# Gated relational graph convolution, then masked graph attention, over 64 graphs

A Trainium2 kernel in raw Bass, and a series of changes to it. Each change is traced through the code, then its result is given.

Sixty-four graphs are processed in 16 groups of four, and `steps` runs every compute engine through a software pipeline whose ages `a` to `e` hold five consecutive groups. TensorE forms the gated products, transposes and attention products in eight PSUM banks, ScalarE does the tanh, exp and several copies out of PSUM, VectorE does the masks, maxima and layer statistics, and GPSIMD does the small normalisation arithmetic and the final scaling into `out_sb`. SP loads groups into rings of four slots and stores results, while many intermediates have two halves. Counting semaphores order the engines: most waits are for `done`, the group's number plus one, and some buffer reuse is ordered only through longer chains of such waits. If any relation number exceeds 1, a second section computes the extra relation messages and runs the pipeline again.

## The inputs

The reference program's inputs, by name, type and shape:

~~~text
x: float32 [64, 128, 128]
adj: int32 [64, 128, 128]
nodemask: float32 [64, 128]
L0_gnn_W_fwd: float32 [128, 128]
L0_gnn_W_bwd: float32 [128, 128]
L0_gnn_W_loop: float32 [128, 128]
L0_gnn_Wg_fwd: float32 [128, 128]
L0_gnn_Wg_bwd: float32 [128, 128]
L0_gnn_Wg_loop: float32 [128, 128]
L0_gnn_b_fwd: float32 [39, 128]
L0_gnn_b_bwd: float32 [39, 128]
L0_gnn_b_loop: float32 [1, 128]
L0_gnn_bg_fwd: float32 [39, 128]
L0_gnn_bg_bwd: float32 [39, 128]
L0_gnn_bg_loop: float32 [1, 128]
L1_gnn_W: float32 [128, 128]
L1_gnn_a: float32 [256]
~~~

## The kernel

This version passes the check below.

~~~python
import concourse.bass as bass
from concourse import mybir
from contextlib import ExitStack
F32 = mybir.dt.float32
BF16 = mybir.dt.bfloat16
I32 = mybir.dt.int32
ALU = mybir.AluOpType
ACT = mybir.ActivationFunctionType
X_AXIS = mybir.AxisListType.X
B, N, D = 64, 128, 128
G = 4
GROUPS = B // G
RING = 4
AGES = 5
RELATIONS = 39
EPS = 1e-5
SLOPE = 0.2
MASKED = -2.0 ** 126
FLOOR = -1e30
WARM_PRODUCTS = 8
PARTS = 3
TERMS = PARTS * G * 2
class Group:
    def __init__(self, quad, offset, live=True):
        self.quad, self.offset, self.live = quad, offset, live
        self.slot = offset % RING
        self.half = offset % 2
        self.done = RING * quad + offset + 1
        self.loads = 16 * (quad + offset // RING + 1)
        self.stores = 16 * (2 * quad + offset // 2 + 2)
    def back(self, n):
        return Group(self.quad, self.offset - n)
def steps(engine, quad0, body, after_first=None):
    def step(quad, j, k):
        groups = []
        for age in range(AGES):
            live = k is None or 0 <= k - age < GROUPS
            groups.append(Group(quad, j - age, live))
        body(*groups)
    for k in range(RING):
        step(quad0, k, k)
        if k == 0 and after_first:
            after_first()
    with engine.Fori(quad0 + 1, quad0 + GROUPS // RING) as quad:
        for j in range(RING):
            step(quad, j, None)
    for j in range(AGES - 1):
        step(quad0 + GROUPS // RING, j, GROUPS + j)
def wait_reuse(engine, semaphore, count):
    if not isinstance(count, int) or count > 0:
        engine.wait_ge(semaphore, count)
def gnn_kernel(nc, x_both, adj, loop_weights, loop_biases, w_dir, wT_dir, wgT_dir, rel_bias, att_weights,
               selectors, out):
    extra_dram = nc.dram_tensor("relation_messages", [N, B, D], F32, kind="Internal").ap()
    ctx = ExitStack()
    with ctx:
        def sb(name, shape, dt=F32):
            return ctx.enter_context(nc.sbuf_tensor(name, shape, dt))
        def sem(name):
            return ctx.enter_context(nc.semaphore(name))
        x_sb = sb("x_sb", [128, RING, 2, G, 128])
        adj_sb = sb("adj_sb", [N, RING, G, N], I32)
        extra_sb = sb("extra_sb", [N, RING, G, D])
        gate_sb = sb("gate_sb", [N, 2, G, D])
        vals_sb = sb("vals_sb", [N, 2, G, D])
        one_sb = sb("one_sb", [N, 2, G, N])
        zero_sb = sb("zero_sb", [N, RING, G, N], BF16)
        sum_sb = sb("sum_sb", [N, 2, G, D])
        y_sb = sb("y_sb", [N, RING, G, D])
        stats1 = sb("stats1", [N, 2, G, 6])
        mv1 = sb("mv1", [N, 2, G, 2])
        norm1 = sb("norm1", [N, RING, 2, G])
        yT_sb = sb("yT_sb", [D, 2, G, N])
        wh_sb = sb("wh_sb", [N, RING, G, D + 2])
        parts_sb = sb("parts_sb", [N, 2, PARTS, G, 2], BF16)
        rest_sb = sb("rest_sb", [N, 2, G, 2])
        rows_sb = sb("rows_sb", [TERMS, 2, N], BF16)
        slope_sb = sb("slope_sb", [N, 2, G, N])
        logit_sb = sb("logit_sb", [N, 2, G, N])
        rowmax = sb("rowmax", [N, 2, G])
        negmax = sb("negmax", [N, 2, G])
        e_sb = sb("e_sb", [N, 2, G, N])
        rowsum = sb("rowsum", [N, 2, G])
        safesum = sb("safesum", [N, 2, G])
        y_scale = sb("y_scale", [N, 2, G])
        eT_sb = sb("eT_sb", [N, 2, G, N])
        z_sb = sb("z_sb", [N, 2, G, D])
        stats2 = sb("stats2", [N, 2, G, 6])
        mv2 = sb("mv2", [N, 2, G, 2])
        norm2 = sb("norm2", [N, 2, 5, G])
        out_sb = sb("out_sb", [N, 2, G, D])
        adj_over = sb("adj_over", [N, 2, G, N])
        adj_sum = sb("adj_sum", [N, 2])
        adj_total = sb("adj_total", [N, 1])
        adj_high = sb("adj_high", [N, 1])
        flag_sb = sb("flag_sb", [1, 1], I32)
        ident_bf = sb("ident_bf", [128, 128], BF16)
        masked_ident = sb("masked_ident", [128, 128], BF16)
        sel_f = sb("sel_f", [TERMS, 2, G, N])
        sel = sb("sel", [TERMS, 2, G, N], BF16)
        ones_f = sb("ones_f", [128, 1])
        ones_bf = sb("ones_bf", [128, 128], BF16)
        zeros_f = sb("zeros_f", [128, 128])
        zero_cols = sb("zero_cols", [N, G, 2])
        neg_one = sb("neg_one", [N, 1])
        act_warm = sb("act_warm", [N, 1])
        neg_half = sb("neg_half", [N, G])
        eps_sb = sb("eps_sb", [N, G])
        loop_in = sb("loop_in", [D, 3 * D])
        whg = sb("whg", [D, 2 * D])
        att_in = sb("att_in", [D, 4 * D + 4])
        w1u = sb("w1u", [D, D + 2])
        wdir_sb = sb("wdir_sb", [D, 2, D])
        wgTdir_sb = sb("wgTdir_sb", [D, 2, D])
        whg_dir = sb("whg_dir", [D, 2, 2 * D])
        bias_in = sb("bias_in", [128, 2 * D])
        bias_rest = sb("bias_rest", [128, 2 * D])
        bias_part = sb("bias_part", [128, PARTS, 2 * D], BF16)
        bias_bf = sb("bias_bf", [128, 2, 2 * D], BF16)
        rel_adj = sb("rel_adj", [N, N], I32)
        rel_xT = sb("rel_xT", [D, N])
        rel_adjf = sb("rel_adjf", [N, N])
        rel_adjT = sb("rel_adjT", [N, N])
        rel_hg = sb("rel_hg", [N, 2, 2 * D])
        rel_rows = sb("rel_rows", [N, 2, 2 * D])
        rel_pre = sb("rel_pre", [N, 2, 2 * D])
        rel_gate = sb("rel_gate", [N, 2, D])
        rel_mask = sb("rel_mask", [N, 2, N])
        rel_vals = sb("rel_vals", [N, 2, D])
        rel_id = sb("rel_id", [N, 1])
        rel_out = sb("rel_out", [N, D])
        w_sb, wgT_sb, wT_sb = (loop_in[:, i * D:(i + 1) * D] for i in range(3))
        ident, centre_sb, watt_sb = (att_in[:, i * D:(i + 1) * D] for i in range(3))
        a_sb = att_in[:, 3 * D:3 * D + 2]
        w1u_raw = att_in[:, 3 * D + 2:4 * D + 4]
        def bank(name, free=(512,), dt=F32):
            return ctx.enter_context(nc.psum_tensor(name, [128, *free], dt))
        ps_t0 = bank("ps_t0", (G, 128))
        ps_t1 = bank("ps_t1", (G, 128))
        ps_hg = [bank(f"ps_hg{i}", (2, 256)) for i in range(2)]
        ps_o = bank("ps_o", (G, 128))
        ps_w0 = bank("ps_w0")
        ps_w1 = bank("ps_w1")
        ps_m = bank("ps_m", (G, 128))
        wh_ps = [t[:, 0:2 * (D + 2)].rearrange("p (b d) -> p b d", b=2) for t in (ps_w0, ps_w1)]
        rows_ps = ps_w0[0:TERMS, 384:448].bitcast(BF16)
        logit_ps = ps_w1[:, :].rearrange("p (b d) -> p b d", b=G)
        s_x = [sem(f"x_in{i}") for i in range(RING)]
        s_adj = [sem(f"adj_in{i}") for i in range(RING)]
        s_extra = [sem(f"extra_in{i}") for i in range(RING)]
        s_stored = [sem(f"stored{i}") for i in range(2)]
        s_w0, s_w1 = sem("loop_weights_in"), sem("loop_biases_in")
        s_w2, s_w3 = sem("attention_weights_in"), sem("selectors_in")
        names = ("hg_ready0 hg_ready1 gate_ready0 gate_ready1 vals0_ready vals_ready one_ready zero_ready over_ready total_ready "
                 "o_ready sum_ready y_ready stats1_ready mv1_ready var1_ready rstd1_ready "
                 "yT_ready yT_copied wh_ready0 wh_ready1 wh_copied hi_ready rest_ready mid_ready parts_ready "
                 "rows_ready rows_copied logit_ready slope_ready lrelu_ready rowmax_ready negmax_ready e_ready eT_ready "
                 "eT_copied m_ready safesum_ready y_scale_ready square_ready eps_ready z_ready stats2_ready mv2_ready negmean2_ready var2_ready "
                 "rstd2_ready out_ready")
        s = {name: sem(name) for name in names.split()}
        s_const = sem("constants_ready")
        s_setup_pe = sem("setup_products")
        s_setup_dve = sem("setup_copies")
        s_flag = sem("flag_steps")
        s_dir_in, s_dir_pe, s_dir_dve = sem("dir_weights_in"), sem("dir_products"), sem("dir_copies")
        s_rel_in, s_rel_rows, s_rel_store = sem("rel_in"), sem("rel_rows_in"), sem("rel_stored")
        s_rel_pe, s_rel_dve, s_rel_act = sem("rel_products"), sem("rel_vector"), sem("rel_gates")
        REL_PE = RELATIONS + 5
        REL_DVE = 4 * RELATIONS + 4
        LOOP_COPIES = 8
        block = ctx.enter_context(nc.Block())
        @block.sync
        def _(sp):
            QUADS = GROUPS // RING
            def load(g, first):
                wait_reuse(sp, s["vals_ready"], g.back(RING).done)
                wait_reuse(sp, s["y_ready"], g.back(RING).done)
                wait_reuse(sp, s["zero_ready"], g.back(RING).done)
                wait_reuse(sp, s["one_ready"], g.back(RING).done)
                wait_reuse(sp, s["over_ready"], g.back(RING).done)
                at = RING * (g.quad - first) + g.offset
                sp.dma_start(x_sb[:, g.slot].rearrange("p t b n -> p (t b n)"), x_both[:, bass.ds(at, 1), :])\
                    .then_inc(s_x[g.slot], 16)
                sp.dma_start(adj_sb[:, g.slot], adj[:, bass.ds(at * G, G), :]).then_inc(s_adj[g.slot], 16)
                if first:
                    sp.dma_start(extra_sb[:, g.slot], extra_dram[:, bass.ds(at * G, G), :])\
                        .then_inc(s_extra[g.slot], 16)
            def store(g, first):
                at = RING * (g.quad - first) + g.offset
                sp.wait_ge(s["out_ready"], g.done)
                sp.dma_start(out[:, bass.ds(at * G, G), :], out_sb[:, g.half]).then_inc(s_stored[g.half], 16)
            def run(first):
                load(Group(first, 0), first)
                load(Group(first, 1), first)
                for j in range(RING):
                    load(Group(first, j + 2), first)
                with sp.Fori(first + 1, first + QUADS - 1) as quad:
                    for j in range(RING):
                        load(Group(quad, j + 2), first)
                        store(Group(quad, j - RING), first)
                last = first + QUADS - 1
                for j in range(RING):
                    if j < 2:
                        load(Group(last, j + 2), first)
                    store(Group(last, j - RING), first)
                for j in range(RING):
                    store(Group(last, j), first)
                end = Group(last, RING - 1)
                for g in (end.back(1), end):
                    sp.wait_ge(s_stored[g.half], g.stores)
            for half in s_stored:
                sp.sem_inc(half, 16)
            sp.dma_start(loop_in[:, :], loop_weights).then_inc(s_w0, 16)
            run(0)
            sp.wait_ge(s_flag, 4)
            some = sp.value_load(flag_sb[0:1, 0:1], min_val=0, max_val=N)
            with sp.If(some > 0):
                sp.dma_start(wdir_sb[:, :, :], w_dir).then_inc(s_dir_in, 16)
                sp.dma_start(wgTdir_sb[:, :, :], wgT_dir).then_inc(s_dir_in, 16)
                sp.dma_start(whg_dir[:, :, 0:D], wT_dir).then_inc(s_dir_in, 16)
                with sp.Fori(0, B) as b:
                    group, graph = b // G, b % G
                    wait_reuse(sp, s_rel_store, 16 * b)
                    sp.dma_start(rel_xT[:, :], x_both[:, bass.ds(group, 1), bass.ds(graph * N + G * D, N)])\
                        .then_inc(s_rel_in, 16)
                    sp.dma_start(rel_adj[:, :], adj[:, bass.ds(b, 1), :]).then_inc(s_rel_in, 16)
                    with sp.Fori(0, RELATIONS) as r:
                        sp.wait_ge(s_rel_act, RELATIONS * b + r)
                        sp.wait_ge(s_rel_pe, REL_PE * b + r + 4)
                        sp.dma_start(rel_rows[:, :, :].rearrange("p a d -> p (a d)"),
                                     rel_bias[bass.ds(r, 1), :].broadcast_to([128, 4 * D]))\
                            .then_inc(s_rel_rows, 16)
                    sp.wait_ge(s_rel_dve, REL_DVE * (b + 1))
                    sp.dma_start(extra_dram[:, bass.ds(b, 1), :], rel_out[:, :]).then_inc(s_rel_store, 16)
                sp.wait_ge(s_rel_store, 16 * B)
                run(QUADS)
        @block.tensor
        def _(pe):
            pe.wait_ge(s_const, 4)
            for i in range(WARM_PRODUCTS):
                nc.tensor.matmul(ps_m[:, :, :], ones_bf[:, :], ones_bf[:, :].unsqueeze(1).broadcast_to([128, G, 128]),
                                 start=True, stop=True)
            pe.wait_ge(s_w0, 16)
            nc.tensor.matmul(ps_o[:, 0, :], w_sb, wgT_sb, start=True, stop=True).then_inc(s_setup_pe, 1)
            pe.wait_ge(s_setup_dve, LOOP_COPIES)
            def attention_weights():
                pe.wait_ge(s_w2, 16)
                nc.tensor.matmul(ps_m[:, 0, 0:2], watt_sb, a_sb, start=True, stop=True).then_inc(s_setup_pe, 1)
                pe.wait_ge(s_setup_dve, LOOP_COPIES + 2)
                nc.tensor.matmul(ps_m[:, 1:3, :].rearrange("p a b -> p (a b)")[:, 0:D + 2], centre_sb, w1u_raw,
                                 start=True, stop=True).then_inc(s_setup_pe, 1)
                pe.wait_ge(s_setup_dve, LOOP_COPIES + 3)
            def h_g(a, p):
                nc.tensor.matmul(ps_hg[p][:, :, :], ones_bf[0:96, :], bias_bf[0:96, :, :], start=True, stop=False)
                for i in range(2):
                    last = nc.tensor.matmul(ps_hg[p][:, i, :], x_sb[:, a.slot, 1, 2 * p + i, :], whg[:, :],
                                            start=False, stop=(i == 1))
                last.then_inc(s[f"hg_ready{p}"], 1)
            def body(a, b, c, d, e):
                if a.live:
                    pe.wait_ge(s_x[a.slot], a.loads)
                    wait_reuse(pe, s["vals0_ready"], b.done)
                    h_g(a, 0)
                if b.live:
                    pe.wait_ge(s["one_ready"], b.done)
                    pe.wait_ge(s["vals_ready"], b.done)
                    wait_reuse(pe, s["y_ready"], c.done)
                    for i in range(G):
                        last = nc.tensor.matmul(ps_o[:, i, :], one_sb[:, b.half, i, :], vals_sb[:, b.half, i, :],
                                                start=True, stop=True)
                    last.then_inc(s["o_ready"], 1)
                if c.live:
                    pe.wait_ge(s["parts_ready"], c.done)
                    pe.wait_ge(s["wh_copied"], c.done)
                    nc.tensor.transpose(rows_ps, parts_sb[:, c.half].rearrange("n p b t -> n (p b t)"),
                                        ident_bf[:, :]).then_inc(s["rows_ready"], 1)
                if d.live:
                    pe.wait_ge(s["e_ready"], d.done)
                    wait_reuse(pe, s["eT_copied"], e.done)
                    for i in range(G):
                        last = nc.tensor.transpose(ps_t1[:, i, :], e_sb[:, d.half, i, :], ident)
                    last.then_inc(s["eT_ready"], 1)
                if c.live:
                    pe.wait_ge(s["zero_ready"], c.done)
                    pe.wait_ge(s["rows_copied"], c.done)
                    nc.tensor.matmul(logit_ps, masked_ident[:, :], zero_sb[:, c.slot], start=True, stop=False)
                    nc.tensor.matmul(logit_ps, rows_sb[:, c.half, :], sel[:, 0], start=False, stop=False)
                    for i in range(G):
                        last = nc.tensor.matmul(logit_ps[:, i, :], sel[:, 1, i, :], rows_sb[:, c.half, :],
                                                start=False, stop=(i == G - 1))
                    last.then_inc(s["logit_ready"], 1)
                if b.live:
                    pe.wait_ge(s["y_ready"], b.done)
                    wait_reuse(pe, s["yT_copied"], c.done)
                    for i in range(G):
                        last = nc.tensor.transpose(ps_t0[:, i, :], y_sb[:, b.slot, i, :], ident)
                    last.then_inc(s["yT_ready"], 1)
                if d.live:
                    pe.wait_ge(s["eT_copied"], d.done)
                    wait_reuse(pe, s["z_ready"], e.done)
                    for i in range(G):
                        last = nc.tensor.matmul(ps_m[:, i, :], eT_sb[:, d.half, i, :], wh_sb[:, d.slot, i, 0:D],
                                                start=True, stop=True)
                    last.then_inc(s["m_ready"], 1)
                if a.live:
                    h_g(a, 1)
                if b.live:
                    pe.wait_ge(s["yT_copied"], b.done)
                    wait_reuse(pe, s["rows_copied"], c.done)
                    for p in range(2):
                        if p == 1:
                            wait_reuse(pe, s["lrelu_ready"], c.done)
                        for i in range(2):
                            last = nc.tensor.matmul(wh_ps[p][:, i, :], yT_sb[:, b.half, 2 * p + i, :], w1u[:, :],
                                                    start=True, stop=True)
                        last.then_inc(s[f"wh_ready{p}"], 1)
            steps(pe, 0, body, attention_weights)
            pe.wait_ge(s_flag, 2)
            pe.wait_ge(s["yT_copied"], GROUPS)
            nc.tensor.matmul(ps_t0[0:1, 0, 0:1], adj_high[:, :], ones_f[:, :], start=True, stop=True)\
                .then_inc(s_flag, 1)
            pe.wait_ge(s_flag, 4)
            some = pe.value_load(flag_sb[0:1, 0:1], min_val=0, max_val=N)
            with pe.If(some > 0):
                pe.wait_ge(s_dir_in, 48)
                for i in range(2):
                    last = nc.tensor.matmul(ps_o[:, i, :], wdir_sb[:, i, :], wgTdir_sb[:, i, :], start=True, stop=True)
                last.then_inc(s_dir_pe, 1)
                pe.wait_ge(s_dir_dve, 1)
                with pe.Fori(0, B) as b:
                    pe.wait_ge(s_rel_in, 32 * b + 32)
                    pe.wait_ge(s_rel_dve, REL_DVE * b + 1)
                    nc.tensor.transpose(ps_t1[:, 0, :], rel_adjf[:, :], ident).then_inc(s_rel_pe, 1)
                    for i in range(2):
                        nc.tensor.matmul(ps_hg[i][:, 0, :], rel_xT[:, :], whg_dir[:, i, :], start=True, stop=True)\
                            .then_inc(s_rel_pe, 1)
                    nc.tensor.matmul(ps_o[:, 0, :], zeros_f[:, :], zeros_f[:, :], start=True, stop=False)\
                        .then_inc(s_rel_pe, 1)
                    with pe.Fori(0, RELATIONS) as r:
                        pe.wait_ge(s_rel_dve, REL_DVE * b + 4 * r + 7)
                        nc.tensor.matmul(ps_o[:, 0, :], rel_mask[:, 0, :], rel_vals[:, 0, :], start=False, stop=False)
                        nc.tensor.matmul(ps_o[:, 0, :], rel_mask[:, 1, :], rel_vals[:, 1, :], start=False, stop=False)\
                            .then_inc(s_rel_pe, 1)
                    nc.tensor.matmul(ps_o[:, 0, :], zeros_f[:, :], zeros_f[:, :], start=False, stop=True)\
                        .then_inc(s_rel_pe, 1)
                    pe.wait_ge(s_rel_dve, REL_DVE * (b + 1))
                steps(pe, GROUPS // RING, body)
        @block.scalar
        def _(act):
            act.dma_start(bias_in[:, :], loop_biases.broadcast_to([128, 2 * D])).then_inc(s_w1, 16)
            act.dma_start(att_in[:, 0:4 * D + 2], att_weights).then_inc(s_w2, 16)
            act.dma_start(sel_f[:, :, :, :], selectors.rearrange("r (c b n) -> r c b n", c=2, b=G)).then_inc(s_w3, 16)
            act.wait_ge(s_const, 4)
            nc.scalar.activation(act_warm[:, :], neg_one[:, :], ACT.Tanh, scale=0.5)
            def gates(a, p):
                act.wait_ge(s[f"hg_ready{p}"], a.done)
                nc.scalar.activation(gate_sb[:, a.half, 2 * p:2 * p + 2, :], ps_hg[p][:, :, D:2 * D],
                                     ACT.Tanh, scale=0.5).then_inc(s[f"gate_ready{p}"], 1)
            def body(a, b, c, d, e):
                if d.live:
                    act.wait_ge(s["negmax_ready"], d.done)
                    for i in range(G):
                        last = nc.scalar.activation(e_sb[:, d.half, i, :], logit_sb[:, d.half, i, :], ACT.Exp,
                                                    bias=negmax[:, d.half, i:i + 1],
                                                    accum_out=rowsum[:, d.half, i:i + 1])
                    last.then_inc(s["e_ready"], 1)
                if c.live:
                    act.wait_ge(s["rows_ready"], c.done)
                    wait_reuse(act, s["logit_ready"], e.done)
                    nc.scalar.copy(rows_sb[:, c.half, :], rows_ps).then_inc(s["rows_copied"], 1)
                if a.live:
                    wait_reuse(act, s["vals_ready"], c.done)
                    gates(a, 0)
                if d.live:
                    act.wait_ge(s["eT_ready"], d.done)
                    nc.scalar.copy(eT_sb[:, d.half], ps_t1[:, :, :]).then_inc(s["eT_copied"], 1)
                if c.live:
                    act.wait_ge(s["logit_ready"], c.done)
                    wait_reuse(act, s["lrelu_ready"], e.done)
                    nc.scalar.mul(slope_sb[:, c.half], logit_ps, SLOPE).then_inc(s["slope_ready"], 1)
                if b.live:
                    act.wait_ge(s["yT_ready"], b.done)
                    wait_reuse(act, s["wh_ready1"], b.back(2).done)
                    nc.scalar.copy(yT_sb[:, b.half], ps_t0[:, :, :]).then_inc(s["yT_copied"], 1)
                if a.live:
                    act.wait_ge(s_adj[a.slot], a.loads)
                    wait_reuse(act, s["total_ready"], c.done)
                    nc.scalar.activation(adj_over[:, a.half], adj_sb[:, a.slot], ACT.Relu, bias=neg_one[:, :],
                                         accum_out=adj_sum[:, a.half:a.half + 1]).then_inc(s["over_ready"], 1)
                if a.live:
                    gates(a, 1)
                if b.live:
                    act.wait_ge(s["rstd1_ready"], b.done)
                    for i in range(G):
                        if i % 2 == 0:
                            act.wait_ge(s[f"wh_ready{i // 2}"], b.done)
                        last = nc.scalar.mul(wh_sb[:, b.slot, i, :], wh_ps[i // 2][:, i % 2, :],
                                             norm1[:, b.slot, 1, i:i + 1])
                    last.then_inc(s["wh_copied"], 1)
            steps(act, 0, body)
            act.wait_ge(s_flag, 4)
            some = act.value_load(flag_sb[0:1, 0:1], min_val=0, max_val=N)
            with act.If(some > 0):
                with act.Fori(0, B) as b:
                    with act.Fori(0, RELATIONS) as r:
                        act.wait_ge(s_rel_dve, REL_DVE * b + 4 * r + 5)
                        nc.scalar.activation(rel_gate[:, :, :], rel_pre[:, :, D:2 * D], ACT.Tanh, scale=0.5)\
                            .then_inc(s_rel_act, 1)
                steps(act, GROUPS // RING, body)
        @block.vector
        def _(dve):
            nc.vector.memset(bias_bf[:, :, :], 0.0).then_inc(s_const, 1)
            nc.vector.memset(ones_bf[:, :], 1.0).then_inc(s_const, 1)
            nc.vector.memset(neg_one[:, :], -1.0).then_inc(s_const, 1)
            dve.wait_ge(s_w1, 16)
            nc.vector.tensor_scalar(bias_in[:, 0:D], bias_in[:, 0:D], 0.5, None, ALU.mult).then_inc(s_setup_dve, 1)
            dve.wait_ge(s_setup_dve, 1)
            nc.vector.tensor_copy(bias_part[:, 0, :], bias_in[:, :]).then_inc(s_setup_dve, 1)
            dve.wait_ge(s_setup_dve, 2)
            nc.vector.tensor_tensor(bias_rest[:, :], bias_in[:, :], bias_part[:, 0, :], ALU.subtract)\
                .then_inc(s_setup_dve, 1)
            dve.wait_ge(s_setup_dve, 3)
            nc.vector.tensor_copy(bias_part[:, 1, :], bias_rest[:, :]).then_inc(s_setup_dve, 1)
            dve.wait_ge(s_setup_dve, 4)
            nc.vector.tensor_tensor(bias_part[:, 2, :], bias_rest[:, :], bias_part[:, 1, :], ALU.subtract)\
                .then_inc(s_setup_dve, 1)
            dve.wait_ge(s_setup_dve, 5)
            dve.wait_ge(s_const, 4)
            for part in range(PARTS):
                row = 32 * part
                for i in range(2):
                    last = nc.vector.tensor_copy(bias_bf[row:row + 1, i, :], bias_part[row:row + 1, part, :])
            last.then_inc(s_setup_dve, 1)
            dve.wait_ge(s_w0, 16)
            nc.vector.tensor_scalar(whg[:, 0:D], wT_sb, 0.5, None, ALU.mult).then_inc(s_setup_dve, 1)
            dve.wait_ge(s_setup_pe, 1)
            nc.vector.tensor_copy(whg[:, D:2 * D], ps_o[:, 0, :]).then_inc(s_setup_dve, 1)
            def attention_weights():
                dve.wait_ge(s_w2, 16)
                nc.vector.tensor_copy(ident_bf[:, :], ident)
                nc.vector.tensor_scalar(masked_ident[:, :], ident, MASKED, None, ALU.mult)
                dve.wait_ge(s_w3, 16)
                nc.vector.tensor_copy(sel[:, :, :, :], sel_f[:, :, :, :]).then_inc(s_setup_dve, 1)
                dve.wait_ge(s_setup_pe, 2)
                nc.vector.tensor_copy(w1u_raw[:, D:D + 2], ps_m[:, 0, 0:2]).then_inc(s_setup_dve, 1)
                dve.wait_ge(s_setup_pe, 3)
                nc.vector.tensor_copy(w1u[:, :], ps_m[:, 1:3, :].rearrange("p a b -> p (a b)")[:, 0:D + 2])\
                    .then_inc(s_setup_dve, 1)
            def values(a, p):
                dve.wait_ge(s[f"gate_ready{p}"], a.done)
                return nc.vector.scalar_tensor_tensor(
                    vals_sb[:, a.half, 2 * p:2 * p + 2, :], gate_sb[:, a.half, 2 * p:2 * p + 2, :], 1.0,
                    ps_hg[p][:, :, 0:D], ALU.add, ALU.mult)
            def body(a, b, c, d, e, extra=False):
                if a.live:
                    dve.wait_ge(s_adj[a.slot], a.loads)
                    wait_reuse(dve, s["o_ready"], c.done)
                    nc.vector.tensor_scalar(one_sb[:, a.half], adj_sb[:, a.slot], 1, None, ALU.is_equal)\
                        .then_inc(s["one_ready"], 1)
                    wait_reuse(dve, s["logit_ready"], a.back(RING).done)
                    nc.vector.tensor_scalar(zero_sb[:, a.slot], adj_sb[:, a.slot], 0, None, ALU.is_equal)\
                        .then_inc(s["zero_ready"], 1)
                if e.live:
                    dve.wait_ge(s_const, 4)
                    dve.wait_ge(s["stats2_ready"], e.done)
                    for i in range(G):
                        last = nc.vector.bn_aggr(mv2[:, e.half, i, :], stats2[:, e.half, i, :])
                    last.then_inc(s["mv2_ready"], 1)
                if b.live:
                    dve.wait_ge(s["o_ready"], b.done)
                    messages = ps_o[:, :, :]
                    if extra:
                        dve.wait_ge(s_extra[b.slot], b.loads - 16 * (GROUPS // RING))
                        nc.vector.tensor_tensor(sum_sb[:, b.half], ps_o[:, :, :], extra_sb[:, b.slot], ALU.add)\
                            .then_inc(s["sum_ready"], 1)
                        dve.wait_ge(s["sum_ready"], b.done - GROUPS)
                        messages = sum_sb[:, b.half]
                    nc.vector.scalar_tensor_tensor(y_sb[:, b.slot], messages, 0.0, x_sb[:, b.slot, 0], ALU.max, ALU.add)\
                        .then_inc(s["y_ready"], 1)
                if b.live:
                    dve.wait_ge(s["y_ready"], b.done)
                    for i in range(G):
                        last = nc.vector.bn_stats(stats1[:, b.half, i, :], y_sb[:, b.slot, i, :])
                    last.then_inc(s["stats1_ready"], 1)
                if a.live:
                    values(a, 0).then_inc(s["vals0_ready"], 1)
                if b.live:
                    dve.wait_ge(s_const, 4)
                    dve.wait_ge(s["stats1_ready"], b.done)
                    for i in range(G):
                        last = nc.vector.bn_aggr(mv1[:, b.half, i, :], stats1[:, b.half, i, :])
                    last.then_inc(s["mv1_ready"], 1)
                if c.live:
                    dve.wait_ge(s["slope_ready"], c.done)
                    wait_reuse(dve, s["e_ready"], e.done)
                    nc.vector.tensor_tensor(logit_sb[:, c.half], logit_ps, slope_sb[:, c.half], ALU.max)\
                        .then_inc(s["lrelu_ready"], 1)
                if d.live:
                    dve.wait_ge(s["e_ready"], d.done)
                    if not c.live:
                        dve.wait_ge(s["square_ready"], d.back(2).done)
                    nc.vector.tensor_scalar(safesum[:, d.half, :], rowsum[:, d.half, :], 0.5, None, ALU.max)\
                        .then_inc(s["safesum_ready"], 1)
                if c.live:
                    dve.wait_ge(s["lrelu_ready"], c.done)
                    nc.vector.tensor_reduce(rowmax[:, c.half, :], logit_sb[:, c.half], X_AXIS, ALU.max)\
                        .then_inc(s["rowmax_ready"], 1)
                if d.live:
                    dve.wait_ge(s["safesum_ready"], d.done)
                    dve.wait_ge(s["rstd1_ready"], d.done)
                    nc.vector.tensor_tensor(y_scale[:, d.half, :], safesum[:, d.half, :], norm1[:, d.slot, 1, :], ALU.mult)\
                        .then_inc(s["y_scale_ready"], 1)
                if c.live:
                    dve.wait_ge(s["rowmax_ready"], c.done)
                    nc.vector.tensor_scalar(negmax[:, c.half, :], rowmax[:, c.half, :], FLOOR, -1.0,
                                            ALU.max, ALU.mult).then_inc(s["negmax_ready"], 1)
                if d.live:
                    dve.wait_ge(s["y_scale_ready"], d.done)
                    dve.wait_ge(s["m_ready"], d.done)
                    if not c.live:
                        dve.wait_ge(s["out_ready"], d.back(2).done)
                    for i in range(G):
                        last = nc.vector.scalar_tensor_tensor(z_sb[:, d.half, i, :], y_sb[:, d.slot, i, :],
                                                              y_scale[:, d.half, i:i + 1], ps_m[:, i, :],
                                                              ALU.mult, ALU.add)
                    last.then_inc(s["z_ready"], 1)
                if a.live:
                    values(a, 1).then_inc(s["vals_ready"], 1)
                if d.live:
                    dve.wait_ge(s["z_ready"], d.done)
                    for i in range(G):
                        last = nc.vector.bn_stats(stats2[:, d.half, i, :], z_sb[:, d.half, i, :])
                    last.then_inc(s["stats2_ready"], 1)
            steps(dve, 0, body, attention_weights)
            dve.wait_ge(s["total_ready"], GROUPS)
            nc.vector.memset(ones_f[:, :], 1.0).then_inc(s_flag, 1)
            nc.vector.tensor_scalar(adj_high[:, :], adj_total[:, :], 0.0, None, ALU.is_gt).then_inc(s_flag, 1)
            dve.wait_ge(s_flag, 3)
            nc.vector.tensor_copy(flag_sb[:, :], ps_t0[0:1, 0, 0:1]).then_inc(s_flag, 1)
            dve.wait_ge(s_flag, 4)
            some = dve.value_load(flag_sb[0:1, 0:1], min_val=0, max_val=N)
            with dve.If(some > 0):
                nc.vector.memset(zeros_f[:, :], 0.0)
                dve.wait_ge(s_dir_pe, 1)
                nc.vector.tensor_copy(whg_dir[:, :, D:2 * D], ps_o[:, 0:2, :]).then_inc(s_dir_dve, 1)
                with dve.Fori(0, B) as b:
                    dve.wait_ge(s_rel_in, 32 * b + 32)
                    nc.vector.tensor_copy(rel_adjf[:, :], rel_adj[:, :]).then_inc(s_rel_dve, 1)
                    dve.wait_ge(s_rel_pe, REL_PE * b + 3)
                    nc.vector.tensor_copy(rel_adjT[:, :], ps_t1[:, 0, :])
                    nc.vector.tensor_copy(rel_hg[:, 0, :], ps_hg[0][:, 0, :])
                    nc.vector.tensor_copy(rel_hg[:, 1, :], ps_hg[1][:, 0, :]).then_inc(s_rel_dve, 1)
                    nc.vector.memset(rel_id[:, :], 1.0).then_inc(s_rel_dve, 1)
                    with dve.Fori(0, RELATIONS) as r:
                        dve.wait_ge(s_rel_dve, REL_DVE * b + 4 * r + 3)
                        nc.vector.tensor_scalar(rel_id[:, :], rel_id[:, :], 1.0, None, ALU.add).then_inc(s_rel_dve, 1)
                        dve.wait_ge(s_rel_rows, 16 * (RELATIONS * b + r) + 16)
                        nc.vector.tensor_tensor(rel_pre[:, :, :], rel_hg[:, :, :], rel_rows[:, :, :], ALU.add)\
                            .then_inc(s_rel_dve, 1)
                        dve.wait_ge(s_rel_dve, REL_DVE * b + 4 * r + 5)
                        dve.wait_ge(s_rel_pe, REL_PE * b + r + 4)
                        nc.vector.tensor_scalar(rel_mask[:, 0, :], rel_adjT[:, :], rel_id[:, :], 0.5,
                                                ALU.is_equal, ALU.mult)
                        nc.vector.tensor_scalar(rel_mask[:, 1, :], rel_adjf[:, :], rel_id[:, :], 0.5,
                                                ALU.is_equal, ALU.mult).then_inc(s_rel_dve, 1)
                        dve.wait_ge(s_rel_act, RELATIONS * b + r + 1)
                        nc.vector.scalar_tensor_tensor(rel_vals[:, :, :], rel_gate[:, :, :], 1.0,
                                                       rel_pre[:, :, 0:D], ALU.add, ALU.mult).then_inc(s_rel_dve, 1)
                    dve.wait_ge(s_rel_pe, REL_PE * (b + 1))
                    wait_reuse(dve, s_rel_store, 16 * b)
                    nc.vector.tensor_copy(rel_out[:, :], ps_o[:, 0, :]).then_inc(s_rel_dve, 1)
                def body_extra(a, b, c, d, e):
                    body(a, b, c, d, e, extra=True)
                steps(dve, GROUPS // RING, body_extra)
        @block.gpsimd
        def _(pool):
            nc.gpsimd.memset(neg_half[:, :], -0.5)
            nc.gpsimd.memset(zero_cols[:, :, :], 0.0)
            nc.gpsimd.memset(adj_total[:, :], 0.0)
            nc.gpsimd.memset(eps_sb[:, :], EPS).then_inc(s_const, 1)
            pool.wait_ge(s_const, 4)
            def body(a, b, c, d, e):
                if c.live:
                    e_cols = wh_sb[:, c.slot, :, D:D + 2]
                    pool.wait_ge(s["wh_copied"], c.done)
                    wait_reuse(pool, s["rows_ready"], e.done)
                    nc.gpsimd.tensor_tensor(parts_sb[:, c.half, 0], e_cols, zero_cols[:, :, :], ALU.add)\
                        .then_inc(s["hi_ready"], 1)
                    pool.wait_ge(s["hi_ready"], c.done)
                    nc.gpsimd.tensor_tensor(rest_sb[:, c.half], e_cols, parts_sb[:, c.half, 0], ALU.subtract)\
                        .then_inc(s["rest_ready"], 1)
                    pool.wait_ge(s["rest_ready"], c.done)
                    nc.gpsimd.tensor_tensor(parts_sb[:, c.half, 1], rest_sb[:, c.half], zero_cols[:, :, :], ALU.add)\
                        .then_inc(s["mid_ready"], 1)
                    pool.wait_ge(s["mid_ready"], c.done)
                    nc.gpsimd.tensor_tensor(parts_sb[:, c.half, 2], rest_sb[:, c.half], parts_sb[:, c.half, 1],
                                            ALU.subtract).then_inc(s["parts_ready"], 1)
                if e.live:
                    pool.wait_ge(s_stored[e.half], e.back(2).stores)
                    pool.wait_ge(s["safesum_ready"], e.done)
                    nc.gpsimd.tensor_tensor(norm2[:, e.half, 0, :], safesum[:, e.half, :], safesum[:, e.half, :], ALU.mult)\
                        .then_inc(s["square_ready"], 1)
                    pool.wait_ge(s["square_ready"], e.done)
                    nc.gpsimd.tensor_tensor(norm2[:, e.half, 1, :], norm2[:, e.half, 0, :], eps_sb[:, :], ALU.mult)\
                        .then_inc(s["eps_ready"], 1)
                    pool.wait_ge(s["eps_ready"], e.done)
                    pool.wait_ge(s["mv2_ready"], e.done)
                    nc.gpsimd.tensor_tensor(norm2[:, e.half, 3, :], mv2[:, e.half, :, 1], norm2[:, e.half, 1, :], ALU.add)\
                        .then_inc(s["var2_ready"], 1)
                    nc.gpsimd.tensor_scalar(norm2[:, e.half, 2, :], mv2[:, e.half, :, 0], -1.0, 1.0, ALU.mult, ALU.mult)\
                        .then_inc(s["negmean2_ready"], 1)
                    pool.wait_ge(s["var2_ready"], e.done)
                    nc.gpsimd.tensor_tensor(norm2[:, e.half, 4, :], norm2[:, e.half, 3, :], neg_half[:, :], ALU.pow)\
                        .then_inc(s["rstd2_ready"], 1)
                if b.live:
                    pool.wait_ge(s["mv1_ready"], b.done)
                    nc.gpsimd.tensor_tensor(norm1[:, b.slot, 0, :], mv1[:, b.half, :, 1], eps_sb[:, :], ALU.add)\
                        .then_inc(s["var1_ready"], 1)
                    pool.wait_ge(s["var1_ready"], b.done)
                    nc.gpsimd.tensor_tensor(norm1[:, b.slot, 1, :], norm1[:, b.slot, 0, :], neg_half[:, :], ALU.pow)\
                        .then_inc(s["rstd1_ready"], 1)
                if a.live:
                    pool.wait_ge(s["over_ready"], a.done)
                    wait_reuse(pool, s["total_ready"], b.done)
                    nc.gpsimd.tensor_tensor(adj_total[:, :], adj_total[:, :], adj_sum[:, a.half:a.half + 1], ALU.add)\
                        .then_inc(s["total_ready"], 1)
                if e.live:
                    pool.wait_ge(s_const, 4)
                    pool.wait_ge(s["rstd2_ready"], e.done)
                    pool.wait_ge(s["negmean2_ready"], e.done)
                    for i in range(G):
                        last = nc.gpsimd.tensor_scalar(out_sb[:, e.half, i, :], z_sb[:, e.half, i, :],
                                                       norm2[:, e.half, 2, i:i + 1], norm2[:, e.half, 4, i:i + 1],
                                                       ALU.add, ALU.mult)
                    last.then_inc(s["out_ready"], 1)
            steps(pool, 0, body)
            pool.wait_ge(s_flag, 4)
            some = pool.value_load(flag_sb[0:1, 0:1], min_val=0, max_val=N)
            with pool.If(some > 0):
                steps(pool, GROUPS // RING, body)
def kernel(x, adj, nodemask, L0_gnn_W_fwd, L0_gnn_W_bwd, L0_gnn_W_loop, L0_gnn_Wg_fwd, L0_gnn_Wg_bwd,
           L0_gnn_Wg_loop, L0_gnn_b_fwd, L0_gnn_b_bwd, L0_gnn_b_loop, L0_gnn_bg_fwd, L0_gnn_bg_bwd,
           L0_gnn_bg_loop, L1_gnn_W, L1_gnn_a):
    import numpy as np
    import concourse.bacc as bacc
    from concourse.bass_utils import run_bass_kernel_spmd
    selectors = np.zeros((PARTS, G, 2, 2, G, N), np.float32)
    for b in range(G):
        for which in range(2):
            selectors[:, b, which, which, b, :] = 1.0
    grouped = np.asarray(x).reshape(GROUPS, G, N, D)
    x_both = np.stack([grouped.transpose(2, 0, 1, 3), grouped.transpose(3, 0, 1, 2)], axis=2)
    identity = np.eye(D, dtype=np.float32)
    def beside(*parts):
        return np.concatenate([np.asarray(t) for t in parts], axis=1)
    def stacked(fwd, bwd):
        return np.stack([np.asarray(fwd), np.asarray(bwd)], axis=1)
    arrays = {
        "x_both": x_both.reshape(128, GROUPS, 2 * G * 128), "adj": np.asarray(adj).transpose(1, 0, 2),
        "loop_weights": beside(L0_gnn_W_loop, np.asarray(L0_gnn_Wg_loop).T, np.asarray(L0_gnn_W_loop).T),
        "loop_biases": beside(L0_gnn_b_loop, L0_gnn_bg_loop),
        "w_dir": stacked(L0_gnn_W_fwd, L0_gnn_W_bwd),
        "wT_dir": stacked(np.asarray(L0_gnn_W_fwd).T, np.asarray(L0_gnn_W_bwd).T),
        "wgT_dir": stacked(np.asarray(L0_gnn_Wg_fwd).T, np.asarray(L0_gnn_Wg_bwd).T),
        "rel_bias": beside(L0_gnn_b_fwd, L0_gnn_bg_fwd, L0_gnn_b_bwd, L0_gnn_bg_bwd),
        "att_weights": beside(identity, identity - np.float32(1.0 / D), L1_gnn_W, np.asarray(L1_gnn_a).reshape(2, D).T,
                              np.asarray(L1_gnn_W).T),
        "selectors": selectors.reshape(TERMS, 2 * G * N),
    }
    arrays = {name: np.ascontiguousarray(a) for name, a in arrays.items()}
    nc = bacc.Bacc("TRN2", target_bir_lowering=False, num_devices=1)
    ins = [nc.dram_tensor(name, a.shape, mybir.dt.from_np(a.dtype), kind="ExternalInput").ap()
           for name, a in arrays.items()]
    out = nc.dram_tensor("out", (N, B, D), F32, kind="ExternalOutput").ap()
    gnn_kernel(nc, *ins, out)
    r = run_bass_kernel_spmd(nc, [arrays], core_ids=[0])
    return np.ascontiguousarray(r.results[0]["out"].transpose(1, 0, 2))
~~~

## The check

Each version is built for the chip and then run in the instruction-level simulator with its race detector on. The run must end, and the outputs must be finite and agree with the reference within bounds. A version can fail by a data race (a PSUM bank conflict among them), a semaphore race, a deadlock, NaN or inf, wrong values, a read of memory that it has not written, or a refusal by the build. The simulator fills memory that was never written with NaN and refuses most reads of bytes that still belong to an earlier tile.

## Change 1, to the kernel above

This one passes the check and is taken as given; a later change starts from it.

~~~diff
--- before.py
+++ after.py
@@ -409,7 +409,7 @@
                 steps(act, GROUPS // RING, body)
         @block.vector
         def _(dve):
-            nc.vector.memset(bias_bf[:, :, :], 0.0).then_inc(s_const, 1)
+            nc.vector.memset(bias_bf[:, :], 0.0).then_inc(s_const, 1)
             nc.vector.memset(ones_bf[:, :], 1.0).then_inc(s_const, 1)
             nc.vector.memset(neg_one[:, :], -1.0).then_inc(s_const, 1)
             dve.wait_ge(s_w1, 16)
~~~

## Change 2, on top of change 1

~~~diff
--- before.py
+++ after.py
@@ -17,7 +17,7 @@
 SLOPE = 0.2
 MASKED = -2.0 ** 126
 FLOOR = -1e30
-WARM_PRODUCTS = 8
+WARM_PRODUCTS = (7, 3)
 PARTS = 3
 TERMS = PARTS * G * 2
 class Group:
@@ -116,7 +116,7 @@
         bias_in = sb("bias_in", [128, 2 * D])
         bias_rest = sb("bias_rest", [128, 2 * D])
         bias_part = sb("bias_part", [128, PARTS, 2 * D], BF16)
-        bias_bf = sb("bias_bf", [128, 2, 2 * D], BF16)
+        bias_bf = sb("bias_bf", [128, 2 * D], BF16)
         rel_adj = sb("rel_adj", [N, N], I32)
         rel_xT = sb("rel_xT", [D, N])
         rel_adjf = sb("rel_adjf", [N, N])
@@ -236,22 +236,26 @@
                 run(QUADS)
         @block.tensor
         def _(pe):
+            def warm(products):
+                for _ in range(products):
+                    nc.tensor.matmul(ps_m[:, :, :], ones_bf[:, :], ones_bf[:, :].unsqueeze(1).broadcast_to([128, G, 128]),
+                                     start=True, stop=True)
             pe.wait_ge(s_const, 4)
-            for i in range(WARM_PRODUCTS):
-                nc.tensor.matmul(ps_m[:, :, :], ones_bf[:, :], ones_bf[:, :].unsqueeze(1).broadcast_to([128, G, 128]),
-                                 start=True, stop=True)
+            warm(WARM_PRODUCTS[0])
             pe.wait_ge(s_w0, 16)
             nc.tensor.matmul(ps_o[:, 0, :], w_sb, wgT_sb, start=True, stop=True).then_inc(s_setup_pe, 1)
+            warm(WARM_PRODUCTS[1])
+            pe.wait_ge(s_w2, 16)
+            nc.tensor.matmul(ps_m[:, 0, 0:2], watt_sb, a_sb, start=True, stop=True).then_inc(s_setup_pe, 1)
             pe.wait_ge(s_setup_dve, LOOP_COPIES)
             def attention_weights():
-                pe.wait_ge(s_w2, 16)
-                nc.tensor.matmul(ps_m[:, 0, 0:2], watt_sb, a_sb, start=True, stop=True).then_inc(s_setup_pe, 1)
                 pe.wait_ge(s_setup_dve, LOOP_COPIES + 2)
                 nc.tensor.matmul(ps_m[:, 1:3, :].rearrange("p a b -> p (a b)")[:, 0:D + 2], centre_sb, w1u_raw,
                                  start=True, stop=True).then_inc(s_setup_pe, 1)
                 pe.wait_ge(s_setup_dve, LOOP_COPIES + 3)
+            both_biases = bias_bf[0:96, :].unsqueeze(1).broadcast_to([96, 2, 2 * D])
             def h_g(a, p):
-                nc.tensor.matmul(ps_hg[p][:, :, :], ones_bf[0:96, :], bias_bf[0:96, :, :], start=True, stop=False)
+                nc.tensor.matmul(ps_hg[p][:, :, :], ones_bf[0:96, :], both_biases, start=True, stop=False)
                 for i in range(2):
                     last = nc.tensor.matmul(ps_hg[p][:, i, :], x_sb[:, a.slot, 1, 2 * p + i, :], whg[:, :],
                                             start=False, stop=(i == 1))
@@ -428,21 +432,20 @@
             dve.wait_ge(s_const, 4)
             for part in range(PARTS):
                 row = 32 * part
-                for i in range(2):
-                    last = nc.vector.tensor_copy(bias_bf[row:row + 1, i, :], bias_part[row:row + 1, part, :])
+                last = nc.vector.tensor_copy(bias_bf[row:row + 1, :], bias_part[row:row + 1, part, :])
             last.then_inc(s_setup_dve, 1)
             dve.wait_ge(s_w0, 16)
             nc.vector.tensor_scalar(whg[:, 0:D], wT_sb, 0.5, None, ALU.mult).then_inc(s_setup_dve, 1)
             dve.wait_ge(s_setup_pe, 1)
             nc.vector.tensor_copy(whg[:, D:2 * D], ps_o[:, 0, :]).then_inc(s_setup_dve, 1)
+            dve.wait_ge(s_w2, 16)
+            nc.vector.tensor_copy(ident_bf[:, :], ident)
+            nc.vector.tensor_scalar(masked_ident[:, :], ident, MASKED, None, ALU.mult)
+            dve.wait_ge(s_w3, 16)
+            nc.vector.tensor_copy(sel[:, :, :, :], sel_f[:, :, :, :]).then_inc(s_setup_dve, 1)
+            dve.wait_ge(s_setup_pe, 2)
+            nc.vector.tensor_copy(w1u_raw[:, D:D + 2], ps_m[:, 0, 0:2]).then_inc(s_setup_dve, 1)
             def attention_weights():
-                dve.wait_ge(s_w2, 16)
-                nc.vector.tensor_copy(ident_bf[:, :], ident)
-                nc.vector.tensor_scalar(masked_ident[:, :], ident, MASKED, None, ALU.mult)
-                dve.wait_ge(s_w3, 16)
-                nc.vector.tensor_copy(sel[:, :, :, :], sel_f[:, :, :, :]).then_inc(s_setup_dve, 1)
-                dve.wait_ge(s_setup_pe, 2)
-                nc.vector.tensor_copy(w1u_raw[:, D:D + 2], ps_m[:, 0, 0:2]).then_inc(s_setup_dve, 1)
                 dve.wait_ge(s_setup_pe, 3)
                 nc.vector.tensor_copy(w1u[:, :], ps_m[:, 1:3, :].rearrange("p a b -> p (a b)")[:, 0:D + 2])\
                     .then_inc(s_setup_dve, 1)
~~~

The change stores one copy of the bias rows in `bias_bf` and broadcasts it in `h_g`, splits the warm-up products, and moves part of `attention_weights` ahead of `steps`. Two things are to be checked: whether `both_biases` gives both halves of `ps_hg` the same bias, and whether the reordered waits on `s_setup_pe` and `s_setup_dve` can all be met with every operand ready.

`both_biases` takes 96 rows of 256 elements and repeats them over a new dimension of 2. The product thus streams the same 256 columns twice into `ps_hg[p]`, 512 fp32 columns, one bank. `bias_bf[:, :]` clears the smaller tensor, and one copy per part fills rows 0, 32 and 64 completely. The increment stays on the third copy, the sixth of `s_setup_dve`. Both halves receive the sum of the same three parts.

TensorE raises `s_setup_pe` to 1 with the `ps_o` product and to 2 with the `watt_sb` product. These need only `s_const`, `s_w0` and `s_w2`, none of which depends on a later TensorE instruction. VectorE reaches 8 after `s_setup_pe` 1, 9 with `sel`, and 10 with `w1u_raw` after `s_setup_pe` 2.

TensorE waits for 8, issues both `h_g` calls of step 0, and waits for 10. From TensorE, VectorE's step 0 needs only those products, through the gates. The `centre_sb` product then finds `w1u_raw` complete and raises 3; VectorE copies `w1u`, making 11, and TensorE passes its last setup wait. Each read of `ps_m` precedes the next write.

Verdict: it passes the check.

Result: the version passed the check.

## Change 3, on top of change 2

~~~diff
--- before.py
+++ after.py
@@ -84,7 +84,7 @@
         safesum = sb("safesum", [N, 2, G])
         y_scale = sb("y_scale", [N, 2, G])
         eT_sb = sb("eT_sb", [N, 2, G, N])
-        z_sb = sb("z_sb", [N, 2, G, D])
+        z_sb = sb("z_sb", [N, RING, G, D])
         stats2 = sb("stats2", [N, 2, G, 6])
         mv2 = sb("mv2", [N, 2, G, 2])
         norm2 = sb("norm2", [N, 2, 5, G])
@@ -252,7 +252,6 @@
                 pe.wait_ge(s_setup_dve, LOOP_COPIES + 2)
                 nc.tensor.matmul(ps_m[:, 1:3, :].rearrange("p a b -> p (a b)")[:, 0:D + 2], centre_sb, w1u_raw,
                                  start=True, stop=True).then_inc(s_setup_pe, 1)
-                pe.wait_ge(s_setup_dve, LOOP_COPIES + 3)
             both_biases = bias_bf[0:96, :].unsqueeze(1).broadcast_to([96, 2, 2 * D])
             def h_g(a, p):
                 nc.tensor.matmul(ps_hg[p][:, :, :], ones_bf[0:96, :], both_biases, start=True, stop=False)
@@ -273,6 +272,8 @@
                         last = nc.tensor.matmul(ps_o[:, i, :], one_sb[:, b.half, i, :], vals_sb[:, b.half, i, :],
                                                 start=True, stop=True)
                     last.then_inc(s["o_ready"], 1)
+                if a.live and not d.live:
+                    h_g(a, 1)
                 if c.live:
                     pe.wait_ge(s["parts_ready"], c.done)
                     pe.wait_ge(s["wh_copied"], c.done)
@@ -306,7 +307,7 @@
                         last = nc.tensor.matmul(ps_m[:, i, :], eT_sb[:, d.half, i, :], wh_sb[:, d.slot, i, 0:D],
                                                 start=True, stop=True)
                     last.then_inc(s["m_ready"], 1)
-                if a.live:
+                if a.live and d.live:
                     h_g(a, 1)
                 if b.live:
                     pe.wait_ge(s["yT_copied"], b.done)
@@ -387,11 +388,13 @@
                     wait_reuse(act, s["wh_ready1"], b.back(2).done)
                     nc.scalar.copy(yT_sb[:, b.half], ps_t0[:, :, :]).then_inc(s["yT_copied"], 1)
                 if a.live:
+                    if not d.live:
+                        gates(a, 1)
                     act.wait_ge(s_adj[a.slot], a.loads)
                     wait_reuse(act, s["total_ready"], c.done)
                     nc.scalar.activation(adj_over[:, a.half], adj_sb[:, a.slot], ACT.Relu, bias=neg_one[:, :],
                                          accum_out=adj_sum[:, a.half:a.half + 1]).then_inc(s["over_ready"], 1)
-                if a.live:
+                if a.live and d.live:
                     gates(a, 1)
                 if b.live:
                     act.wait_ge(s["rstd1_ready"], b.done)
@@ -401,6 +404,8 @@
                         last = nc.scalar.mul(wh_sb[:, b.slot, i, :], wh_ps[i // 2][:, i % 2, :],
                                              norm1[:, b.slot, 1, i:i + 1])
                     last.then_inc(s["wh_copied"], 1)
+                if a.live and d.live:
+                    gates(a, 1)
             steps(act, 0, body)
             act.wait_ge(s_flag, 4)
             some = act.value_load(flag_sb[0:1, 0:1], min_val=0, max_val=N)
@@ -532,7 +537,7 @@
                 if d.live:
                     dve.wait_ge(s["z_ready"], d.done)
                     for i in range(G):
-                        last = nc.vector.bn_stats(stats2[:, d.half, i, :], z_sb[:, d.half, i, :])
+                        last = nc.vector.bn_stats(stats2[:, d.half, i, :], z_sb[:, d.slot, i, :])
                     last.then_inc(s["stats2_ready"], 1)
             steps(dve, 0, body, attention_weights)
             dve.wait_ge(s["total_ready"], GROUPS)
@@ -632,7 +637,7 @@
                     pool.wait_ge(s["rstd2_ready"], e.done)
                     pool.wait_ge(s["negmean2_ready"], e.done)
                     for i in range(G):
-                        last = nc.gpsimd.tensor_scalar(out_sb[:, e.half, i, :], z_sb[:, e.half, i, :],
+                        last = nc.gpsimd.tensor_scalar(out_sb[:, e.half, i, :], z_sb[:, e.slot, i, :],
                                                        norm2[:, e.half, 2, i:i + 1], norm2[:, e.half, 4, i:i + 1],
                                                        ALU.add, ALU.mult)
                     last.then_inc(s["out_ready"], 1)
~~~

The change gives `z_sb` `RING` slots, edits its index in `bn_stats` and the `out_sb` loop, drops a `s_setup_dve` wait, and rearranges calls of `h_g(a, 1)` and `gates(a, 1)`. Two things are to be checked: whether writer and readers of `z_sb` use the same slot for a group, and whether `gate_ready1` rises exactly once per group.

The writer of `z_sb` keeps `z_sb[:, d.half, i, :]`, while `bn_stats` reads `z_sb[:, d.slot, i, :]` and the `out_sb` loop reads `z_sb[:, e.slot, i, :]`. Group 2 is written to slot 0 and read from slot 2, which nothing writes. This is a fault, first reached by `bn_stats` in step 5. It needs `m_ready` for group 2, hence `eT_copied` from ScalarE's step 5.

ScalarE's body holds `if a.live and d.live:` with `gates(a, 1)` twice, before and after the `wh_sb` block. Step 3 is the first with both live. The first call raises `gate_ready1` to 4, and VectorE's `values(a, 1)` for group 3 may then read `ps_hg[1]`. The second call needs only `hg_ready1` at 4, already met, and reads `ps_hg[1]` again.

The waits between the calls, `rstd1_ready` and `wh_ready0`/`wh_ready1`, reach VectorE no further than `lrelu_ready` of group 1, which precedes `values(a, 1)`. The two reads share one 2 KiB bank on all partitions, unordered. The Trainium skill, "PSUM — Partial Sum Buffer", counts read against read as a collision. ScalarE's step 3 precedes its step 5, so this is met first.

Verdict: it fails with a data race.

Result: the version failed with a data race.

~~~text
PsumBankConflict: PSUM bank conflict (core 0): Activation READ(ps_hg1) and the earlier DVE READ(ps_hg1) both use PSUM bank 3, partitions 0-31, and nothing orders them: the earlier instruction is DVE instruction #73 and engine Activation is only synchronized with DVE instructions through #64. Two engines may not access one 2048-byte PSUM bank within the same 32-partition quadrant at the same time, reads included and whether or not their bytes overlap (here partitions 0-127 on DVE and 0-127 on Activation): the bank is one single-ported RAM per partition and the hardware does not arbitrate. On trn2 the NEFF runs to completion and NRT reports TRAINIUM_NC_ERROR_TYPE_PSUM_COLLISION (NRT_EXEC_COMPLETED_WITH_ERR, code 1004), a colliding read can return corrupted data and a colliding Activation or DVE write is mostly dropped; measured for every pairing of a PE write, an Activation read or write and a DVE read or write in one block, clean across quadrants and across banks. Order the two with a semaphore wait, or put them on different banks. (neuron-cc's scheduler fences such pairs, in a pass concourse does not run; Tile serializes the accesses to each PSUM bank.)
[cut]
~~~

## Change 4, on top of change 2

~~~diff
--- before.py
+++ after.py
@@ -252,7 +252,6 @@
                 pe.wait_ge(s_setup_dve, LOOP_COPIES + 2)
                 nc.tensor.matmul(ps_m[:, 1:3, :].rearrange("p a b -> p (a b)")[:, 0:D + 2], centre_sb, w1u_raw,
                                  start=True, stop=True).then_inc(s_setup_pe, 1)
-                pe.wait_ge(s_setup_dve, LOOP_COPIES + 3)
             both_biases = bias_bf[0:96, :].unsqueeze(1).broadcast_to([96, 2, 2 * D])
             def h_g(a, p):
                 nc.tensor.matmul(ps_hg[p][:, :, :], ones_bf[0:96, :], both_biases, start=True, stop=False)
@@ -273,6 +272,8 @@
                         last = nc.tensor.matmul(ps_o[:, i, :], one_sb[:, b.half, i, :], vals_sb[:, b.half, i, :],
                                                 start=True, stop=True)
                     last.then_inc(s["o_ready"], 1)
+                if a.live and not d.live:
+                    h_g(a, 1)
                 if c.live:
                     pe.wait_ge(s["parts_ready"], c.done)
                     pe.wait_ge(s["wh_copied"], c.done)
@@ -306,8 +307,6 @@
                         last = nc.tensor.matmul(ps_m[:, i, :], eT_sb[:, d.half, i, :], wh_sb[:, d.slot, i, 0:D],
                                                 start=True, stop=True)
                     last.then_inc(s["m_ready"], 1)
-                if a.live:
-                    h_g(a, 1)
                 if b.live:
                     pe.wait_ge(s["yT_copied"], b.done)
                     wait_reuse(pe, s["rows_copied"], c.done)
@@ -318,6 +317,8 @@
                             last = nc.tensor.matmul(wh_ps[p][:, i, :], yT_sb[:, b.half, 2 * p + i, :], w1u[:, :],
                                                     start=True, stop=True)
                         last.then_inc(s[f"wh_ready{p}"], 1)
+                if a.live and d.live:
+                    h_g(a, 1)
             steps(pe, 0, body, attention_weights)
             pe.wait_ge(s_flag, 2)
             pe.wait_ge(s["yT_copied"], GROUPS)
@@ -387,12 +388,12 @@
                     wait_reuse(act, s["wh_ready1"], b.back(2).done)
                     nc.scalar.copy(yT_sb[:, b.half], ps_t0[:, :, :]).then_inc(s["yT_copied"], 1)
                 if a.live:
+                    if not d.live:
+                        gates(a, 1)
                     act.wait_ge(s_adj[a.slot], a.loads)
                     wait_reuse(act, s["total_ready"], c.done)
                     nc.scalar.activation(adj_over[:, a.half], adj_sb[:, a.slot], ACT.Relu, bias=neg_one[:, :],
                                          accum_out=adj_sum[:, a.half:a.half + 1]).then_inc(s["over_ready"], 1)
-                if a.live:
-                    gates(a, 1)
                 if b.live:
                     act.wait_ge(s["rstd1_ready"], b.done)
                     for i in range(G):
@@ -401,6 +402,8 @@
                         last = nc.scalar.mul(wh_sb[:, b.slot, i, :], wh_ps[i // 2][:, i % 2, :],
                                              norm1[:, b.slot, 1, i:i + 1])
                     last.then_inc(s["wh_copied"], 1)
+                if a.live and d.live:
+                    gates(a, 1)
             steps(act, 0, body)
             act.wait_ge(s_flag, 4)
             some = act.value_load(flag_sb[0:1, 0:1], min_val=0, max_val=N)
@@ -583,21 +586,6 @@
             nc.gpsimd.memset(eps_sb[:, :], EPS).then_inc(s_const, 1)
             pool.wait_ge(s_const, 4)
             def body(a, b, c, d, e):
-                if c.live:
-                    e_cols = wh_sb[:, c.slot, :, D:D + 2]
-                    pool.wait_ge(s["wh_copied"], c.done)
-                    wait_reuse(pool, s["rows_ready"], e.done)
-                    nc.gpsimd.tensor_tensor(parts_sb[:, c.half, 0], e_cols, zero_cols[:, :, :], ALU.add)\
-                        .then_inc(s["hi_ready"], 1)
-                    pool.wait_ge(s["hi_ready"], c.done)
-                    nc.gpsimd.tensor_tensor(rest_sb[:, c.half], e_cols, parts_sb[:, c.half, 0], ALU.subtract)\
-                        .then_inc(s["rest_ready"], 1)
-                    pool.wait_ge(s["rest_ready"], c.done)
-                    nc.gpsimd.tensor_tensor(parts_sb[:, c.half, 1], rest_sb[:, c.half], zero_cols[:, :, :], ALU.add)\
-                        .then_inc(s["mid_ready"], 1)
-                    pool.wait_ge(s["mid_ready"], c.done)
-                    nc.gpsimd.tensor_tensor(parts_sb[:, c.half, 2], rest_sb[:, c.half], parts_sb[:, c.half, 1],
-                                            ALU.subtract).then_inc(s["parts_ready"], 1)
                 if e.live:
                     pool.wait_ge(s_stored[e.half], e.back(2).stores)
                     pool.wait_ge(s["safesum_ready"], e.done)
@@ -631,7 +619,27 @@
                     pool.wait_ge(s_const, 4)
                     pool.wait_ge(s["rstd2_ready"], e.done)
                     pool.wait_ge(s["negmean2_ready"], e.done)
-                    for i in range(G):
+                    for i in range(1):
+                        nc.gpsimd.tensor_scalar(out_sb[:, e.half, i, :], z_sb[:, e.half, i, :],
+                                                       norm2[:, e.half, 2, i:i + 1], norm2[:, e.half, 4, i:i + 1],
+                                                       ALU.add, ALU.mult)
+                if b.live:
+                    e_cols = wh_sb[:, b.slot, :, D:D + 2]
+                    pool.wait_ge(s["wh_copied"], b.done)
+                    wait_reuse(pool, s["rows_ready"], d.done)
+                    nc.gpsimd.tensor_tensor(parts_sb[:, b.half, 0], e_cols, zero_cols[:, :, :], ALU.add)\
+                        .then_inc(s["hi_ready"], 1)
+                    pool.wait_ge(s["hi_ready"], b.done)
+                    nc.gpsimd.tensor_tensor(rest_sb[:, b.half], e_cols, parts_sb[:, b.half, 0], ALU.subtract)\
+                        .then_inc(s["rest_ready"], 1)
+                    pool.wait_ge(s["rest_ready"], b.done)
+                    nc.gpsimd.tensor_tensor(parts_sb[:, b.half, 1], rest_sb[:, b.half], zero_cols[:, :, :], ALU.add)\
+                        .then_inc(s["mid_ready"], 1)
+                    pool.wait_ge(s["mid_ready"], b.done)
+                    nc.gpsimd.tensor_tensor(parts_sb[:, b.half, 2], rest_sb[:, b.half], parts_sb[:, b.half, 1],
+                                            ALU.subtract).then_inc(s["parts_ready"], 1)
+                if e.live:
+                    for i in range(1, G):
                         last = nc.gpsimd.tensor_scalar(out_sb[:, e.half, i, :], z_sb[:, e.half, i, :],
                                                        norm2[:, e.half, 2, i:i + 1], norm2[:, e.half, 4, i:i + 1],
                                                        ALU.add, ALU.mult)
~~~

The change moves `h_g(a, 1)` and `gates(a, 1)`, drops a `s_setup_dve` wait, and computes `parts_sb` at age `b`, between the first `out_sb` instruction and the rest. Two things are to be checked: whether the `wh_copied` wait for `b` on GPSIMD can always be met, and whether each half of `z_sb` is overwritten only after the `out_sb` instructions have read it.

GPSIMD now waits for `wh_copied` of `b` after the first `out_sb` instruction. ScalarE raises it once `rstd1_ready` and both `wh_ready` counts for `b` arrive. GPSIMD raised `rstd1_ready` earlier in the same step. TensorE's `wh_ps` products wait for `yT_copied` of `b` and for `rows_copied` and `lrelu_ready` of `c`, whose parts GPSIMD finished one step before. None of these needs the remaining `out_sb` instructions, so the wait can be met.

While `c` is live, VectorE's `z_sb` write has no `out_ready` wait. It is tied to GPSIMD through `m_ready`, which follows TensorE's wait for `parts_ready` of `c`. In the version it starts from, those parts came after the whole `out_sb` loop of the preceding step.

Take VectorE's step 5: it writes group 2 into half 0 of `z_sb`, which held group 0. The wait is for group 3's parts, computed in GPSIMD's step 4 as `b`. They now follow only `i` = 0 of group 0's `out_sb` loop; `i` = 1 to 3 come afterwards. VectorE's write at `i` = 1 is unordered against GPSIMD's read of the same columns, so `out_sb` can receive group 2's values.

Verdict: it fails with a data race.

Result: the version failed with a data race.

~~~text
RaceCondition: Single-core race (core 0)
WRITE(z_sb) without proper synchronization with prior op READ(z_sb) which is Pool instruction #46, but this WRITE is only synchronized with Pool instructions through #45.
Prior Instruction I-3199 :  PL TensorScalarPtr out=[dt.float32@out_sb_set+128:[[1024, 128], [1, 128]]] in=[dt.float32@z_sb_set+128:[[1024, 128], [1, 128]], dt.float32@norm2_set+9:[[40, 128], [1, 1]], dt.float32@norm2_set+17:[[40, 128], [1, 1]]] op0=AluOpType.add reverse0=False op1=AluOpType.mult reverse1=False apply_transpose=False is_tensor_scalar_addr=False is_scalar_tensor_tensor=False is_tensor_tensor_scan=False negate_second_output=False 
[cut]
~~~
